# A change to a kernel

A Trainium2 kernel in Tile for eight cores. Each change is traced through the code before it is run; then its result is given, and at the end why.

## The inputs

From the reference program:

~~~python
kernel_name = 'mk_vit_tower_d1_tok_img1024_r4_5c4c7e'
~~~

The reference program's inputs, by name, type and shape, before any split over the cores:

~~~text
x: bfloat16 [64, 3, 224, 224]
L0_tok_W: bfloat16 [768, 256]
L0_attn_Wq_down: bfloat16 [256, 1024]
L0_attn_Wk_down: bfloat16 [256, 1024]
L0_attn_Wv_down: bfloat16 [256, 1024]
L0_attn_Wq_up_c: bfloat16 [64, 8]
L0_attn_Wq_up_e: bfloat16 [64, 8]
L0_attn_Wk_up_c: bfloat16 [64, 8]
L0_attn_Wk_up_e: bfloat16 [64, 8]
L0_attn_Wv_up: bfloat16 [64, 16]
L0_attn_Wc: bfloat16 [256, 256]
L0_ffn_w1: bfloat16 [1024, 256]
L0_ffn_b1: bfloat16 [1024]
L0_ffn_w2: bfloat16 [256, 1024]
L0_ffn_b2: bfloat16 [256]
~~~

## The kernel

This version passes the check below.

~~~python
from contextlib import ExitStack
import numpy as np
import ml_dtypes
import concourse.bass as bass
from concourse import mybir
from concourse.replica_groups import get_cc_xor_peer_info
BF = mybir.dt.bfloat16
FH = mybir.dt.float16
F32 = mybir.dt.float32
ACTF = mybir.ActivationFunctionType
ALU = mybir.AluOpType
AX = mybir.AxisListType
T = 196
NI = 8
PAIR = 2 * T
NG = NI // 2
LAG = 7
NTOK = NI * T
TT = 112
EPS = 1e-5
SHIFT = 36.0
M_MAX = 3.0e4
L_HI = float(np.exp(80.0))
L_LO = float(np.exp(-74.0))
def input_shard_spec():
    return {"x": (("core_a", "core_b", "hbm"), None, None, None)}
def _constants():
    bf = ml_dtypes.bfloat16
    ident = np.eye(128, dtype=np.float32)
    q = np.arange(128)[:, None]
    k = np.arange(128)[None, :]
    mask = np.where(k > q, -1e30, 0.0).astype(np.float32)
    mask4 = np.tile(mask, (1, 4))
    sel = np.zeros((128, 4, 128), np.float32)
    for g in range(4):
        for t in range(4):
            sel[32 * g + t, t, :] = -1.0
    gm = np.zeros((128, 128), np.float32)
    for g in range(4):
        b = 32 * g
        for d in range(8):
            gm[b + d, b + d] = 1.0
            for src in (8, 16):
                for dst in (8, 16):
                    gm[b + src + d, b + dst + d] = 1.0
    ones = np.full((128, 128), 1.0 / 256, np.float32)
    cen = np.zeros((128, 2, 256), np.float32)
    for c in range(2):
        for p in range(128):
            cen[p, c, :] = -1.0 / 256
            cen[p, c, c * 128 + p] += 1.0
    gneg = np.zeros((128, 128), np.float32)
    for g in range(4):
        gneg[32 * g : 32 * g + 32, 32 * g + 24] = -0.5
    bfc = np.concatenate([ident, mask4, ones, cen.reshape(128, -1), gneg], axis=1).astype(bf)
    fhc = np.concatenate([sel.reshape(128, -1), gm, ident], axis=1).astype(np.float16)
    inv = 1.0 / 10000.0 ** (np.arange(0, 8, 2, dtype=np.float32) / 8)
    fr = np.arange(T, dtype=np.float32)[:, None] * inv[None, :]
    emb = np.concatenate([fr, fr], axis=-1).T
    slot = np.concatenate([np.ones((8, T)), np.cos(emb), np.sin(emb), np.zeros((8, T))], axis=0)
    row24 = (np.arange(128) % 32 == 24).astype(np.float32)[:, None]
    tab = np.concatenate([np.tile(np.tile(slot, (4, 1)), (1, 2)), row24], axis=1).astype(np.float32)
    return bfc, fhc, tab
def kernel(tc, ins, outs):
    nc = tc.nc
    out = outs[0]
    x = ins["x"]
    bfc_np, fhc_np, tab_np = _constants()
    fhc_d = nc.inline_tensor(fhc_np, name="fhc")
    bfc_d = nc.inline_tensor(bfc_np, name="bfc")
    tab_d = nc.inline_tensor(tab_np, name="ropetab")
    with (
        tc.tile_pool(name="const", bufs=1) as cp,
        tc.tile_pool(name="wk", bufs=2) as wk,
        tc.tile_pool(name="dram", bufs=1, space=bass.MemoryType.DRAM) as dp,
        tc.tile_pool(name="mm", bufs=4, space=bass.MemoryType.PSUM) as mm,
        tc.tile_pool(name="sps", bufs=2, space=bass.MemoryType.PSUM) as sps,
    ):
        su_cm = tc.tile_pool(name="setup", bufs=1)
        su = su_cm.__enter__()
        nc.scalar.preload_act_table_set("natural_log_exp_and_others")
        xs = []
        def load_x(g, engs):
            t = su.tile([96, 14, 224], BF, name="xs", bufs=2)
            for k in range(6):
                engs[k % len(engs)].dma_start(
                    out=t[16 * k : 16 * k + 16],
                    in_=x[2 * g + k // 3, k % 3].rearrange("(py i) w -> i py w", i=16),
                )
            xs.append(t)
        hsc = [dp.tile([96, 3136], BF, name=f"scr{g}") for g in range(NG)]
        xtok = []
        wd = {}
        def permute_x(g):
            xp = su.tile([96, 3136], BF, name="xp", bufs=2)
            xpv = xp[:].rearrange("p (j py px) -> p j py px", j=16, py=14)
            xsv = xs[g][:].rearrange("p py (px j) -> p j py px", j=16)
            if g == 0:
                nc.vector.tensor_copy(xpv[:, :, 0:9], xsv[:, :, 0:9])
                nc.scalar.copy(xpv[:, :, 9:14], xsv[:, :, 9:14])
            else:
                for j in range(0, 16, 8):
                    nc.vector.tensor_copy(xpv[:, j : j + 8], xsv[:, j : j + 8])
            nc.sync.dma_start(out=hsc[g][:], in_=xp[:])
            if g == 0:
                load_wd("v", nc.sync)
            t = su.tile([98, 4, 768], BF, name="xtok", bufs=2)
            nc.sync.dma_start(
                out=t[:], in_=hsc[g][:].rearrange("p f -> (p f)").rearrange("(a p f) -> p a f", a=4, f=768)
            )
            xtok.append(t)
        ET = mybir.EngineType
        order = ExitStack()
        order.enter_context(tc.manual_schedule(engines={ET.PE, ET.Activation, ET.DVE, ET.Pool, ET.SP}))
        load_x(0, (nc.sync, nc.scalar))
        bfc = cp.tile([128, bfc_np.shape[1]], BF, name="bfc")
        nc.scalar.dma_start(out=bfc[:], in_=bfc_d[:])
        ident = bfc[:, 0:128]
        mask4 = bfc[:, 128:640]
        ones = bfc[:, 640:768]
        cen = bfc[:, 768:1280].rearrange("p (c f) -> p c f", c=2)
        gneg = bfc[:, 1280:1408]
        us = su.tile([128, 48], BF, name="us")
        uo = 0
        uoff = {}
        for n in ("q_up_c", "q_up_e", "k_up_c", "k_up_e", "v_up"):
            w = ins[f"L0_attn_W{n}"]
            d = w.shape[1]
            uoff[n] = uo
            nc.gpsimd.dma_start(out=us[:, uo : uo + d], in_=w[:, :].unsqueeze(0).to_broadcast([2, 64, d]))
            uo += d
        def load_wd(n, eng):
            wd[n] = su.tile([128, 2, 1024], BF, name=f"wd{n}")
            eng.dma_start(out=wd[n][:], in_=ins[f"L0_attn_W{n}_down"].rearrange("(k p) h -> p k h", p=128))
        load_wd("q", nc.scalar)
        permute_x(0)
        load_wd("k", nc.scalar)
        wtok = cp.tile([128, 6, 256], BF, name="wtok")
        nc.scalar.dma_start(out=wtok[:], in_=ins["L0_tok_W"].rearrange("(k p) h -> p k h", p=128))
        fhc = cp.tile([128, fhc_np.shape[1]], FH, name="fhc")
        nc.scalar.dma_start(out=fhc[:], in_=fhc_d[:])
        sel = fhc[:, 0:512].rearrange("p (t k) -> p t k", t=4)
        gmat = fhc[:, 512:640]
        identh = fhc[:, 640:768]
        tabt = cp.tile([128, PAIR + 1], F32, name="tab")
        nc.scalar.dma_start(out=tabt[:], in_=tab_d[:])
        tab = tabt[:, 0:PAIR]
        kone = tabt[:, PAIR : PAIR + 1]
        load_x(1, (nc.sync,))
        wc = cp.tile([128, 2, 256], BF, name="wc")
        w1n = su.tile([128, 8, 256], BF, name="w1n")
        w2n = su.tile([128, 2, 1024], BF, name="w2n")
        b1b = cp.tile([128, 8], BF, name="b1b")
        b1 = cp.tile([128, 8], F32, name="b1")
        b2 = cp.tile([128, 256], BF, name="b2")
        def late_loads():
            load_x(2, (nc.sync,))
            permute_x(1)
            load_x(3, (nc.sync,))
            nc.sync.dma_start(out=wc[:], in_=ins["L0_attn_Wc"].rearrange("(k p) h -> p k h", p=128))
            nc.sync.dma_start(out=w1n[:], in_=ins["L0_ffn_w1"].rearrange("(k p) d -> p k d", p=128))
            nc.sync.dma_start(out=w2n[:], in_=ins["L0_ffn_w2"].rearrange("(k p) h -> p k h", p=128))
            with nc.allow_non_contiguous_dma(reason="small bias"):
                nc.sync.dma_start(out=b1b[:], in_=ins["L0_ffn_b1"].rearrange("(k p) -> p k", p=128))
            nc.sync.dma_start(out=b2[:], in_=ins["L0_ffn_b2"].rearrange("(o d) -> o d", o=1).to_broadcast([128, 256]))
        u = {}
        for n in "qk":
            ut = cp.tile([128, 64], BF, name=f"u{n}")
            nc.gpsimd.memset(ut[:], 0.0)
            c0, e0 = uoff[f"{n}_up_c"], uoff[f"{n}_up_e"]
            for hh in range(2):
                rows = slice(64 * hh, 64 * hh + 64)
                o = 32 * hh
                nc.gpsimd.tensor_copy(ut[rows, o : o + 8], us[rows, c0 : c0 + 8])
                nc.gpsimd.tensor_copy(ut[rows, o + 8 : o + 16], us[rows, e0 : e0 + 8])
                e = us[rows, e0 : e0 + 8].rearrange("p (i two) -> p i two", two=2)
                r = ut[rows, o + 16 : o + 24].rearrange("p (i two) -> p i two", two=2)
                nc.gpsimd.tensor_scalar(r[:, :, 0], e[:, :, 1], -1.0, None, ALU.mult)
                nc.gpsimd.tensor_copy(r[:, :, 1], e[:, :, 0])
            u[n] = ut
        ut = cp.tile([128, 32], BF, name="uv")
        nc.gpsimd.memset(ut[:], 0.0)
        for hh in range(2):
            rows = slice(64 * hh, 64 * hh + 64)
            nc.gpsimd.tensor_copy(ut[rows, 16 * hh : 16 * hh + 16], us[rows, uoff["v_up"] : uoff["v_up"] + 16])
        u["v"] = ut
        eps = cp.tile([128, 1], F32, name="eps")
        nc.gpsimd.memset(eps[:], EPS)
        nshift = cp.tile([128, 1], F32, name="nshift")
        nc.gpsimd.memset(nshift[:], -SHIFT)
        onec = cp.tile([128, 1], F32, name="onec")
        nc.gpsimd.memset(onec[:], 1.0)
        vaug = [cp.tile([128, 2, 16, 17], BF, name=f"vaug{i}") for i in range(NI)]
        for i in range(NI):
            nc.gpsimd.memset(vaug[i][:, :, :, 16], 1.0)
        rcall = cp.tile([128, NG, 2, 2, 16], F32, name="rcall")
        nc.gpsimd.memset(rcall[:], 1.0)
        qas = [cp.tile([128, 4, PAIR], FH, name=f"qa{g}") for g in range(NG)]
        kas = [cp.tile([128, 4, PAIR], FH, name=f"ka{g}") for g in range(NG)]
        hts = [cp.tile([128, 2, PAIR], BF, name=f"ht{g}") for g in range(NG)]
        h1t = cp.tile([128, 2, NTOK], BF, name="h1t")
        z2t = cp.tile([128, 2, NTOK], BF, name="z2t")
        wf = {}
        for n, width in (("q", 64), ("k", 64), ("v", 32)):
            wdt = su.tile([128, 8, 256], BF, name="wdt", bufs=2)
            for i in range(2):
                ps = mm.tile([128, 8, 128], BF, name="mmt", tag="mm")
                for j in range(8):
                    nc.tensor.transpose(ps[:, j, :], wd[n][:, i, j * 128 : (j + 1) * 128], ident)
                (nc.scalar.copy if i else nc.vector.tensor_copy)(wdt[:, :, i * 128 : (i + 1) * 128], ps[:])
            wf[n] = cp.tile([128, 2, 8 * width], FH, name=f"wf{n}")
            for i in range(2):
                ps = mm.tile([128, 512], F32, name="mmt", tag="mm")
                for j in range(8):
                    nc.tensor.matmul(
                        ps[:, j * width : (j + 1) * width],
                        wdt[:, j, i * 128 : (i + 1) * 128],
                        u[n][:],
                        start=True,
                        stop=True,
                    )
                nc.scalar.activation(
                    wf[n][:, i, :], ps[:, 0 : 8 * width], ACTF.Copy, scale=0.25 if n == "q" else 1.0
                )
        w1t = cp.tile([128, 2, 1024], BF, name="w1t")
        w2t = cp.tile([128, 8, 256], BF, name="w2t")
        alpha1 = cp.tile([128, 8], F32, name="alpha1")
        alpha2 = cp.tile([128, 2], F32, name="alpha2")
        def binarize():
            nc.gpsimd.tensor_copy(b1[:], b1b[:])
            nc.vector.tensor_reduce(alpha1[:], w1n[:], AX.X, ALU.add, apply_absolute_value=True)
            nc.vector.tensor_scalar(alpha1[:], alpha1[:], 1.0 / 256, None, ALU.mult)
            yield
            nc.vector.tensor_reduce(alpha2[:], w2n[:], AX.X, ALU.add, apply_absolute_value=True)
            nc.vector.tensor_scalar(alpha2[:], alpha2[:], 1.0 / 1024, None, ALU.mult)
            yield
            s1 = su.tile([128, 8, 256], BF, name="s1")
            s2 = su.tile([128, 2, 1024], BF, name="s2")
            for i in range(2):
                nc.scalar.activation(s1[:, 4 * i : 4 * i + 4], w1n[:, 4 * i : 4 * i + 4], ACTF.Sign)
                yield
                nc.scalar.activation(s2[:, i], w2n[:, i], ACTF.Sign)
                yield
            yield
            for i in range(2):
                nc.vector.tensor_scalar(s2[:, i, :], s2[:, i, :], alpha2[:, i : i + 1], None, ALU.mult)
            for i in range(2):
                yield
                ps = mm.tile([128, 8, 128], BF, name="mmt", tag="mm")
                for j in range(8):
                    nc.tensor.transpose(ps[:, j, :], s1[:, j, i * 128 : (i + 1) * 128], ident)
                nc.vector.tensor_copy(w1t[:, i, :], ps[:].rearrange("p j f -> p (j f)"))
                ps = mm.tile([128, 8, 128], BF, name="mmt", tag="mm")
                for j in range(8):
                    nc.tensor.transpose(ps[:, j, :], s2[:, i, j * 128 : (j + 1) * 128], ident)
                nc.vector.tensor_copy(w2t[:, :, i * 128 : (i + 1) * 128], ps[:])
        def layernorm(src, n, zdst, stage=False):
            hc = []
            sq = wk.tile([128, 2, PAIR], BF, name="sq", bufs=2)
            for m in range(2):
                ps = mm.tile([128, 512], F32, name="mmt", tag="mm")
                for c in range(2):
                    nc.tensor.matmul(
                        ps[:, 0:n], cen[:, c, m * 128 : (m + 1) * 128], src(c), start=(c == 0), stop=(c == 1)
                    )
                if stage:
                    c = wk.tile([128, PAIR], BF, name="hc", bufs=4)
                    nc.vector.tensor_copy(c[:, 0:n], ps[:, 0:n])
                    nc.vector.tensor_tensor(sq[:, m, 0:n], c[:, 0:n], c[:, 0:n], op=ALU.mult)
                    ps = c
                else:
                    nc.scalar.activation(sq[:, m, 0:n], ps[:, 0:n], ACTF.Square)
                hc.append(ps)
            yield
            var = mm.tile([128, 512], F32, name="mmt", tag="mm")
            for m in range(2):
                nc.tensor.matmul(var[:, 0:n], ones, sq[:, m, 0:n], start=(m == 0), stop=(m == 1))
            rstd = wk.tile([128, PAIR], F32, name="rstd", bufs=2)
            nc.scalar.activation(rstd[:, 0:n], var[:, 0:n], ACTF.Ln, bias=eps[:])
            nc.scalar.activation(rstd[:, 0:n], rstd[:, 0:n], ACTF.Exp, scale=-0.5)
            for m in range(2):
                nc.vector.tensor_tensor(zdst[:, m, 0:n], hc[m][:, 0:n], rstd[:, 0:n], op=ALU.mult)
        def front(g):
            qa, ka, ht = qas[g], kas[g], hts[g]
            xt = wk.tile([128, 6, PAIR], BF, name="xt", bufs=1)
            for fp in range(3):
                yield
                ps = mm.tile([128, 2, PAIR], BF, name="mmt", tag="mm")
                for f2 in range(2):
                    f = 2 * fp + f2
                    for a in range(4):
                        nc.tensor.transpose(
                            ps[:, f2, a * 98 : (a + 1) * 98],
                            xtok[g][:, a, f * 128 : (f + 1) * 128],
                            ident[0:98, 0:98],
                        )
                (nc.vector.tensor_copy if fp == 1 else nc.scalar.copy)(xt[:, 2 * fp : 2 * fp + 2, :], ps[:])
            for m in range(2):
                yield
                ps = mm.tile([128, 512], F32, name="mmt", tag="mm")
                for f in range(6):
                    nc.tensor.matmul(
                        ps[:, 0:PAIR], wtok[:, f, m * 128 : (m + 1) * 128], xt[:, f, :], start=(f == 0), stop=(f == 5)
                    )
                nc.scalar.copy(ht[:, m, :], ps[:, 0:PAIR])
            zt = wk.tile([128, 2, PAIR], FH, name="zt", bufs=2)
            yield
            yield from layernorm(lambda c: ht[:, c, :], PAIR, zt)
            kt = wk.tile([128, 4, PAIR], FH, name="kt", bufs=2)
            def kq(t):
                ps = sps.tile([128, 2, 512], F32, name="s", tag="s")
                for i, n in enumerate("kq"):
                    for c in range(2):
                        nc.tensor.matmul(
                            ps[:, i, 0:PAIR], wf[n][:, c, t * 128 : (t + 1) * 128], zt[:, c, :], start=(c == 0), stop=(c == 1)
                        )
                for i, dst in enumerate((kt, qa)):
                    nc.vector.tensor_tensor(dst[:, t, :], ps[:, i, 0:PAIR], tab, op=ALU.mult)
            prs = {}
            def gsum(t):
                ps = mm.tile([128, 512], F32, name="mmt", tag="mm")
                nc.tensor.matmul(ps[:, 0:PAIR], gmat, kt[:, t, :], start=True, stop=True)
                nc.scalar.activation(ka[:, t, :], ps[:, 0:PAIR], ACTF.Identity, bias=kone)
                tmp = wk.tile([128, PAIR], BF, name="tmp", bufs=2)
                prs[t] = wk.tile([128, PAIR], BF, name="pr", bufs=4)
                if t % 2:
                    nc.gpsimd.tensor_tensor(tmp[:], qa[:, t, :], ka[:, t, :], op=ALU.add)
                    nc.gpsimd.tensor_tensor(prs[t][:], tmp[:], qa[:, t, :], op=ALU.mult)
                else:
                    nc.vector.tensor_tensor(tmp[:], qa[:, t, :], ka[:, t, :], op=ALU.add)
                    nc.vector.tensor_tensor(prs[t][:], tmp[:], qa[:, t, :], op=ALU.mult)
            def mrow(t):
                ps = mm.tile([128, 512], F32, name="mmt", tag="mm")
                nc.tensor.matmul(ps[:, 0:PAIR], gneg, prs[t][:], start=True, stop=True)
                nc.vector.scalar_tensor_tensor(
                    qa[:, t, :], ps[:, 0:PAIR], -M_MAX, qa[:, t, :], op0=ALU.max, op1=ALU.add
                )
            def vproj(im):
                va = vaug[2 * g + im]
                o = im * T
                ps = mm.tile([128, 2, 256], F32, name="mmt", tag="mm")
                for kk, (k0, kn) in enumerate(((0, 128), (128, 68))):
                    for c in range(2):
                        nc.tensor.matmul(
                            ps[0:kn, kk, :], zt[:, c, o + k0 : o + k0 + kn], wf["v"][:, c, :], start=(c == 0), stop=(c == 1)
                        )
                    nc.scalar.copy(va[0:kn, kk, :, 0:16], ps[0:kn, kk, :].rearrange("p (h d) -> p h d", h=16))
            yield
            kq(0)
            yield
            kq(1)
            gsum(0)
            yield
            kq(2)
            gsum(1)
            yield
            kq(3)
            mrow(0)
            yield
            gsum(2)
            vproj(0)
            yield
            gsum(3)
            mrow(1)
            yield
            vproj(1)
            mrow(2)
            yield
            mrow(3)
            yield
        def row_max(g, im):
            qa, ka, o = qas[g], kas[g], im * T
            mr = wk.tile([128, 2, 4, 32], FH, name="mr", bufs=1)
            nc.gpsimd.memset(mr[:], 0.0)
            for gp in range(2):
                s = sps.tile([128, 2, 512], F32, name="s", tag="s")
                for a in range(2):
                    nc.tensor.matmul(s[:, a, :], ident, mask4, start=True, stop=False, skip_group_check=True)
                for t in range(4):
                    for a in range(2):
                        r = slice(32 * (2 * gp + a), 32 * (2 * gp + a) + 32)
                        nc.tensor.matmul(
                            s[:, a, t * 128 : (t + 1) * 128], qa[r, t, o : o + 128], ka[r, t, o : o + 128],
                            start=False, stop=True, skip_group_check=True,
                        )
                nc.vector.reduce_max(
                    mr[:, 0, 2 * gp : 2 * gp + 2, 0:4], s[:].rearrange("p a (t k) -> p a t k", t=4), axis=AX.X
                )
                for tp in range(2):
                    s = sps.tile([128, 2, 512], F32, name="s", tag="s")
                    for t2 in range(2):
                        t = 2 * tp + t2
                        for a in range(2):
                            r = slice(32 * (2 * gp + a), 32 * (2 * gp + a) + 32)
                            nc.tensor.matmul(
                                s[0:68, a, t2 * T : (t2 + 1) * T], qa[r, t, o + 128 : o + T], ka[r, t, o : o + T],
                                start=(t2 == 0), stop=False, skip_group_check=True,
                            )
                    for a in range(2):
                        nc.tensor.matmul(
                            s[0:68, a, 0 : 2 * T].rearrange("p (t k) -> p t k", t=2)[:, :, 128:T],
                            ident[0:68, 0:68],
                            mask4[0:68].rearrange("p (t k) -> p t k", t=4)[:, 0:2, 0:68],
                            start=False, stop=True, skip_group_check=True,
                        )
                    nc.vector.reduce_max(
                        mr[0:68, 1, 2 * gp : 2 * gp + 2, 2 * tp : 2 * tp + 2],
                        s[0:68, :, 0 : 2 * T].rearrange("p a (t k) -> p a t k", t=2),
                        axis=AX.X,
                    )
            mt = wk.tile([128, T], FH, name="mt", bufs=1)
            ps = mm.tile([128, 1024], FH, name="mmt", tag="mm")
            nc.tensor.transpose(ps[:, 0:128], mr[:, 0].rearrange("p g t -> p (g t)"), identh)
            nc.tensor.transpose(ps[:, 128:T], mr[0:68, 1].rearrange("p g t -> p (g t)"), identh[0:68, 0:68])
            nc.vector.tensor_copy(mt[:], ps[:, 0:T])
            return mt
        def attend(g, im, yt, exact):
            qa, ka, va, o = qas[g], kas[g], vaug[2 * g + im], im * T
            if exact:
                mt = row_max(g, im)
            bias = {} if exact else {"bias": nshift[:]}
            p0 = wk.tile([128, 2, 2, 2, 2, T], BF, name="p0", bufs=2)
            p1 = wk.tile([128, 2, 2, 4, 68], BF, name="p1", bufs=2)
            def scores(kn, k0, gp, ts, width, pv, n):
                s = sps.tile([128, 2, 512], F32, name="s", tag="s")
                for i, t in enumerate(ts):
                    rs = [slice(32 * (2 * gp + a), 32 * (2 * gp + a) + 32) for a in range(2)]
                    for a in range(2):
                        nc.tensor.matmul(
                            s[0:kn, a, i * width : (i + 1) * width], ka[rs[a], t, o + k0 : o + k0 + kn],
                            qa[rs[a], t, o + k0 : o + T], start=(i == 0), stop=not exact, skip_group_check=True,
                        )
                    for a in range(2 if exact else 0):
                        nc.tensor.matmul(
                            s[0:kn, a, i * width : (i + 1) * width], sel[rs[a], t, 0:kn], mt[rs[a], k0:T],
                            start=False, stop=True, skip_group_check=True,
                        )
                kw = dict(bias)
                if kw:
                    kw["bias"] = nshift[0:kn]
                nc.scalar.activation(
                    pv, s[0:kn, :, 0 : len(ts) * width].rearrange("p a (t k) -> p a t k", t=len(ts)), ACTF.Exp, **kw
                )
                pm = pv.rearrange("p a t k -> p (a t) k")[:, :, 0:kn]
                nc.gpsimd.affine_select(
                    pm, pm, pattern=[[0, 2 * len(ts)], [1, kn]], compare_op=ALU.is_ge, fill=0.0, base=0,
                    channel_multiplier=-1,
                )
            for gp in range(2):
                for tp in range(2):
                    scores(128, 0, gp, (2 * tp, 2 * tp + 1), T, p0[:, gp, tp], 4)
                    yield
                scores(68, 128, gp, (0, 1, 2, 3), 68, p1[0:68, gp], 8)
                yield
            yb = wk.tile([128, 2, 256], BF, name="yb", bufs=2)
            for qt, (q0, qn) in enumerate(((0, 128), (128, 68))):
                if qt:
                    yield
                ps = mm.tile([128, 512], F32, name="mmt", tag="mm")
                yv = ps[:, 0:272].rearrange("p (h d) -> p h d", d=17)
                for h in range(16):
                    if h and h % (8 >> qt) == 0:
                        yield
                    t, gr = h // 4, h % 4
                    pk0 = p0[:, gr // 2, t // 2, gr % 2, t % 2, q0 : q0 + qn]
                    nc.tensor.matmul(yv[0:qn, h, :], pk0, va[:, 0, h, :], start=True, stop=(qt == 0), skip_group_check=True)
                    if qt == 1:
                        nc.tensor.matmul(
                            yv[0:qn, h, :], p1[0:68, gr // 2, gr % 2, t, :], va[0:68, 1, h, :], start=False, stop=True, skip_group_check=True
                        )
                rc = rcall[0:qn, g, im, qt, :]
                nc.vector.reciprocal(rc, yv[0:qn, :, 16])
                nc.vector.tensor_tensor(
                    yb[0:qn, qt, :].rearrange("p (h d) -> p h d", h=16),
                    yv[0:qn, :, 0:16],
                    rc.unsqueeze(2).to_broadcast([qn, 16, 16]),
                    op=ALU.mult,
                )
            yield
            ps = mm.tile([128, 2, 512], BF, name="mmt", tag="mm")
            for c in range(2):
                nc.tensor.transpose(ps[:, c, 0:128], yb[:, 0, c * 128 : (c + 1) * 128], ident)
                nc.tensor.transpose(ps[:, c, 128:T], yb[0:68, 1, c * 128 : (c + 1) * 128], ident[0:68, 0:68])
            nc.scalar.copy(yt[:, :, o : o + T], ps[:, :, 0:T])
        def post(g, yt):
            gs = slice(g * PAIR, (g + 1) * PAIR)
            for m in range(2):
                if m:
                    yield
                ps = mm.tile([128, 512], F32, name="mmt", tag="mm")
                for c in range(2):
                    nc.tensor.matmul(
                        ps[:, 0:PAIR], wc[:, c, m * 128 : (m + 1) * 128], yt[:, c, :], start=(c == 0), stop=(c == 1)
                    )
                nc.vector.tensor_tensor(h1t[:, m, gs], ps[:, 0:PAIR], hts[g][:, m, :], op=ALU.add)
            yield
            yield from layernorm(lambda c: h1t[:, c, gs], PAIR, z2t[:, :, gs], True)
            yield
        def run(gen, n=None):
            for _ in range(1000 if n is None else n):
                if next(gen, run) is run:
                    return False
            return True
        def chain(*gens):
            for gen in gens:
                yield from gen
        def nothing():
            yield
        def steps(gen, n):
            for _ in range(n):
                run(gen, 1)
                yield
        bz = binarize()
        def xload(g):
            permute_x(g)
            yield
        ps = mm.tile([128, 512], F32, name="mmt", tag="mm")
        for _ in range(14):
            nc.tensor.matmul(ps[:], ident, mask4, start=True, stop=True)
        fronts = [front(g) for g in range(NG)]
        yts = [wk.tile([128, 2, PAIR], BF, name="yt", bufs=4) for g in range(NG)]
        first = attend(0, 0, yts[0], False)
        for slot in range(LAG * (NG - 1) + 20):
            if slot == 4:
                late_loads()
            for g in range(2, NG):
                if slot == LAG * (g - 2) + 9:
                    run(xload(g))
            for g in range(NG):
                if slot >= LAG * g:
                    run(fronts[g], 1)
            if slot >= LAG * (NG - 1) + 10 and slot % 2:
                run(first, 1)
        for g in range(NG):
            run(fronts[g])
        side = nothing()
        tail = None
        for i in range(NI):
            g, im = divmod(i, 2)
            att = attend(g, im, yts[g], False) if i else first
            extra = []
            if im == 0 and g > 0:
                extra.append(post(g - 1, yts[g - 1]))
            extra.append(steps(bz, 2))
            if i:
                run(att, 1)
                run(side, 1)
            for k in range(5 if i else 1):
                run(att, 1)
                if tail is not None:
                    run(tail, 1)
                run(side, 1)
            if tail is not None:
                run(tail)
            run(side)
            side = chain(*extra)
            tail = att
        run(side)
        run(bz)
        run(tail)
        run(post(NG - 1, yts[NG - 1]))
        order.close()
        okt = wk.tile([128, NG * 64], F32, name="okt", bufs=1)
        okl = wk.tile([128, NG * 64], F32, name="okl", bufs=1)
        rcf = rcall[:].rearrange("p g i q h -> p (g i q h)")
        nc.vector.tensor_scalar(okt[:], rcf, 1.0 / L_HI, None, ALU.is_ge)
        nc.vector.tensor_scalar(okl[:], rcf, 1.0 / L_LO, None, ALU.is_le)
        nc.vector.tensor_tensor(okt[:], okt[:], okl[:], op=ALU.mult)
        okm = wk.tile([128, 1], F32, name="okm", bufs=1)
        nc.vector.tensor_reduce(okm[:], okt[:], AX.X, ALU.min)
        okp = mm.tile([128, 512], F32, name="mmt", tag="mm")
        nc.tensor.matmul(okp[0:1, 0:1], onec[:], okm[:], start=True, stop=True)
        oki = wk.tile([1, 1], mybir.dt.int32, name="oki", bufs=1)
        nc.vector.tensor_copy(oki[:], okp[0:1, 0:1])
        good = nc.values_load(oki[0:1, 0:1], min_val=0, max_val=128)
        with tc.If(good < 128):
            for g in range(NG):
                yt = wk.tile([128, 2, PAIR], BF, name="yt", bufs=4)
                for im in range(2):
                    run(attend(g, im, yt, True))
                run(post(g, yt))
        su_cm.__exit__(None, None, None)
        fp_cm = tc.tile_pool(name="ffn", bufs=1)
        fp = fp_cm.__enter__()
        NA = NTOK // TT
        pieces = [(0, 4), (4, 8), (8, 12), (12, 14)]
        every = [fp.tile([TT, 8, b - a, 256], BF, name=f"every{i}") for i, (a, b) in enumerate(pieces)]
        mine = [fp.tile([TT, b - a, 256], BF, name=f"mine{i}") for i, (a, b) in enumerate(pieces)]
        ov = out.rearrange("b t d -> (b t) d").rearrange("(r s) d -> r s d", r=8)
        with tc.collective(
            replica_groups=[list(range(8))], shared_outs=[e[:] for e in every], sems=len(pieces)
        ) as cc:
            for pi, (a0, a1) in enumerate(pieces):
                f0, n = a0 * TT, (a1 - a0) * TT
                gt = fp.tile([128, 8, 448], BF, name="gt", bufs=1)
                for j in range(8):
                    ps = mm.tile([128, 512], F32, name="mmt", tag="mm")
                    for c in range(2):
                        nc.tensor.matmul(
                            ps[:, 0:n], w1t[:, c, j * 128 : (j + 1) * 128], z2t[:, c, f0 : f0 + n], start=(c == 0), stop=(c == 1)
                        )
                    nc.scalar.activation(
                        gt[:, j, 0:n], ps[:, 0:n], ACTF.Gelu, bias=b1[:, j : j + 1], scale=alpha1[:, j : j + 1]
                    )
                na = a1 - a0
                gv = gt[:, :, 0:n].rearrange("p j (s a) -> p j s a", a=na)
                hv = h1t[:, :, f0 : f0 + n].rearrange("p c (s a) -> p c s a", a=na)
                for a in range(na):
                    ps = mm.tile([128, 512], F32, name="mmt", tag="mm")
                    for c in range(2):
                        nc.tensor.matmul(
                            ps[0:TT, c * 128 : (c + 1) * 128],
                            hv[:, c, :, a],
                            ident,
                            start=(c == 0),
                            stop=False,
                            skip_group_check=True,
                        )
                    for j in range(8):
                        nc.tensor.matmul(
                            ps[0:TT, 0:256], gv[:, j, :, a], w2t[:, j, :], start=False, stop=(j == 7), skip_group_check=True
                        )
                    nc.vector.tensor_tensor(mine[pi][:, a, :], ps[0:TT, 0:256], b2[0:TT, :], op=ALU.add)
                for arm in tc.SwitchCoreId([mybir.EngineType.Pool], n=128):
                    r = arm.logical % 8
                    if r:
                        nc.gpsimd.memset(every[pi][:, 1:8].rearrange("p r a d -> p (r a d)"), 0.0)
                        to = get_cc_xor_peer_info(arm.logical, r)
                        cc.remote_dma(
                            every[pi][:, r], mine[pi][:], remote_sem=cc.sems[pi],
                            pid=to.peer_pid, routing_id=to.peer_routing_id, dma_engine_mask=to.peer_dma_mask,
                        )
                    else:
                        if pi == 0:
                            cc.wait_entry_barrier(synchronizes=[e[:] for e in every])
                        total = sum(get_cc_xor_peer_info(arm.logical + k, k).peer_dma_mask.bit_count() for k in range(1, 8))
                        cc.wait_inc(cc.sems[pi], total, acquire=[every[pi][:]])
                nc.sync.dma_start(
                    out=ov[0, f0 : f0 + n].rearrange("(p a) d -> p (a d)", p=TT),
                    in_=mine[pi][:].rearrange("p a d -> p (a d)"),
                )
                for lo, hi in ((1, 4), (4, 8)):
                    nc.sync.dma_start(
                        out=ov[lo:hi, f0 : f0 + n].rearrange("r (p a) d -> p r (a d)", p=TT),
                        in_=every[pi][:, lo:hi].rearrange("p r a d -> p r (a d)"),
                    )
        fp_cm.__exit__(None, None, None)
~~~

## The check

Each version is built for the chip and then run in the instruction-level simulator with its race detector on. The run must end, and the outputs must be finite and agree with the reference within bounds. A version can fail by a data race, a semaphore race, a deadlock, NaN or inf, wrong values, a read of memory that it has not written, or a refusal by the build. The simulator fills memory that was never written with NaN and refuses most reads of bytes that still belong to an earlier tile. Tile gives a tile its slot at its first write; tiles of one tag take their slots in the order in which the code first writes them, while other ready work may be reordered; a deadlock over slots is found when the kernel is built. The race detector takes semaphore waits and drains, with what follows from them, as order. Queue order serves between TensorE's matmuls and transposes, except in the row-tile case below; on another engine it does not order a compute instruction's write after an earlier compute instruction's read, whatever the distance. It also counts as data races, when nothing orders them, two engines on one PSUM bank and 32-partition quadrant, reads included; two matmuls from different row tiles of one tiling mode into one bank and quadrant; and two Pool instructions in which different Q7 cores both read or both write the same 16 partitions, the cores being counted from each operand's start partition. A wait on an engine's compute instruction covers its earlier compute instructions. Most reads of SBUF or PSUM bytes last written under another tensor's name are refused, padding included.

## Change 1, to the kernel above

~~~diff
--- before.py
+++ after.py
@@ -529,32 +529,32 @@
             for g in range(NG):
                 if slot >= LAG * g:
                     run(fronts[g], 1)
+            if slot >= LAG * 2 and slot % 3 == 0:
+                run(bz, 1)
             if slot >= LAG * (NG - 1) + 10 and slot % 2:
                 run(first, 1)
         for g in range(NG):
             run(fronts[g])
         side = nothing()
-        tail = None
+        done = tail = None
         for i in range(NI):
             g, im = divmod(i, 2)
             att = attend(g, im, yts[g], False) if i else first
-            extra = []
-            if im == 0 and g > 0:
-                extra.append(post(g - 1, yts[g - 1]))
-            extra.append(steps(bz, 2))
-            if i:
+            for k in range(6 if i else 2):
                 run(att, 1)
-                run(side, 1)
-            for k in range(5 if i else 1):
-                run(att, 1)
+                if k == 1:
+                    if done is not None:
+                        run(done)
+                    if im == 0 and g > 0:
+                        side = chain(side, post(g - 1, yts[g - 1]))
+                    side = chain(side, steps(bz, 1))
                 if tail is not None:
                     run(tail, 1)
-                run(side, 1)
-            if tail is not None:
-                run(tail)
-            run(side)
-            side = chain(*extra)
-            tail = att
+                if k > 1:
+                    run(side, 2 if k > 3 else 1)
+            done, tail = tail, att
+        run(tail, 1)
+        run(done)
         run(side)
         run(bz)
         run(tail)
~~~

### Trace

1. Hunks in order.
 - Front loop: adds `if slot >= LAG * 2 and slot % 3 == 0: run(bz, 1)`, which moves `binarize` steps early (`alpha1`, `alpha2`, `s1`, `s2`, tag "mm", `w1t`, `w2t`).
 - `done = tail = None`: adds a third stage for the image before the tail.
 - Image loop: `range(6 if i else 2)` attend steps. At `k == 1`, `run(done)` and the chaining of `post(g - 1, ...)` and one `bz` step onto `side`. The side runs once for k = 2, 3 and twice for k = 4, 5.
 - The full `run(tail)` and `run(side)` at the end of each trip are removed, and `done, tail = tail, att` replaces them.
 - After the loop: `run(tail, 1)`, `run(done)`. Buffers touched: `p0`, `p1`, `yb` (2 each), `yts`, `h1t`, `z2t`, tags "mm" and "s".

2. Segments of `attend(..., False)`. Six yields follow the six `scores` calls. The AV part yields at h = 8 for qt 0 (7th), at `if qt: yield` (8th), at h = 4, 8, 12 for qt 1 (9th to 11th), and before the final transposes (12th). That makes 13 segments. Only segment 13 runs `nc.scalar.copy(yt[:, :, o : o + T], ps[:, :, 0:T])`, with o = 0 for im 0 and o = 196 for im 1.

3. Early `bz`. LAG is 7, so the condition holds at slots 15, 18, 21, 24, 27, 30, 33, 36 and 39 of range(41), giving nine runs. `w1n` and `w2n` are loaded by `late_loads()` at slot 4, so the DMAs precede the first reads in program order. `binarize` yields after alpha1, after alpha2, four times in the Sign loop, once bare, and then before each of two transpose blocks. Nine yields give ten segments. Segment 9, with the first transposes, lands at slot 39; `s1` and `s2` were written in segments 3 to 6, and `s2` was scaled in place by `alpha2` in segment 8. Segment 10 is left for `steps(bz, 1)`. Producers precede readers.

4. Does the early transpose block exhaust the four "mm" slots? Within segment 9 each `ps` is filled and copied out before the next one is needed. `layernorm` can hold two `hc` tiles across its yield, and `first` holds no AV tile yet: it runs at slots 31, 33, 35, 37 and 39, five segments, all scores. At most two held plus one or two transient tiles fit in four. No cycle closes here.

5. Progress of `first`. Five segments before the loop, then two at i = 0 give seven. At i = 0 `tail` is None and the side is not run, because k reaches only 1. End of trip: done = None, tail = first. `side` is chain(nothing, steps).

6. Trip i = 1 (g = 0, im = 1). att1 gets k = 0..5, so six segments: all scores. `first`, as tail, gets six segments, 8 to 13, and its copy into `yts[0][:, :, 0:196]` is done. Side: at k = 1 another `steps(bz, 1)` is chained. The chain then has yields from nothing, steps and steps, three in all. k = 2 and 3 use one each; at k = 4 the first run takes the third and the next exhausts it. So `side` is empty by the end of trip 1. End of trip: done = first, tail = att1, with att1 at 6 of 13.

7. Trip i = 2 (g = 1, im = 0). k = 0: att2 segment 1, att1 segment 7. k = 1: att2 segment 2, then `run(done)`, where done is `first`, already finished. Next `if im == 0 and g > 0: side = chain(side, post(g - 1, yts[g - 1]))` chains `post(0, yts[0])`, and att1 does segment 8. k = 2: att2 segment 3, att1 segment 9, then `run(side, 1)`.

8. What does that side step read? The old side is exhausted, so the chain enters `post(0, yts[0])` at once. It issues `nc.tensor.matmul(ps[:, 0:PAIR], wc[...], yt[:, c, :], ...)` with the whole 392-column row as moving operand. Has anyone written columns 196..391 of `yts[0]`? Their only writer outside the If is att1's segment 13. att1 reaches segment 12 at k = 5 of trip 2 and runs segment 13 in `run(done)` at k = 1 of trip 3. So the read is issued before its only producer.

9. Could anything postpone the read or supply the bytes? The block is under `tc.manual_schedule` for PE, Activation, DVE, Pool and SP, so written order rules on these engines. Tile derives read-after-write from accesses already traced; the later ACT copy becomes a write after this read, not its producer. `yts` are created by `wk.tile` without a memset, and the slot is given at the copy of image 0, which covers only 0:196. The second half is therefore unwritten under that name. The suspicion does not close: PE reads unwritten SBUF.

10. Does the old order show what was lost? Before, in trip 2 `run(tail)` finished att1 at the end of the trip, and `side = chain(*extra)` was assigned after it, so post(0) first ran in trip 3. The new code keeps the condition `im == 0` but completes each image one trip later. The mistake repeats at i = 4 and i = 6 for groups 1 and 2. Group 3 is safe, since `run(post(NG - 1, ...))` comes after `run(tail)`.

11. Remaining places. `p0`/`p1`: att2 first writes its pair in trip 2. Image 0's reads ended with segment 12 in trip 1, so two buffers serve; image i - 2 always passes segment 12 in trip i - 1. `yb`: image i - 1 first writes it in segment 8, at k = 1, after `run(done)` has issued image i - 2's last reads. Two buffers serve.

12. "mm" in the image loop: the tail keeps one `yv` tile across yields. `post` reads its projection `ps` into `h1t` in the segment that fills it, and `layernorm` with stage=True copies each centred `ps` to SBUF `hc` within its segment, so it holds none across a yield. Four slots suffice. The epilogue `run(tail, 1)`, `run(done)`, `run(side)`, `run(bz)`, `run(tail)` finishes att6, then att7, and leaves no generator half run.

13. Which face does the fault show? The bytes are fresh memory filled with NaN, read by a matmul before any write. The NaN in `h1t` would follow from that read, and LayerNorm would carry it on. The cause met first is the uninitialised read itself, certain on every schedule because PE order is fixed. No race precedes it, and no slot cycle was found. The forecast is a failure by reading unwritten memory in `post(0, yts[0])` during trip 2, with NaN as the alternative label.

Verdict before the run: it reads memory that it has not written, or goes out of bounds (chance of passing: 3 in 100).

### Result

The version read memory that it had not written, or went out of bounds.

~~~text
concourse.bass_interp.WorkerFailure: Worker process crashed during simulation: 1 (exit code 1), 2 (exit code 1), 3 (exit code 1), 4 (exit code 1), 5 (exit code 1), 6 (exit code 1), 7 (exit code 1), 8 (exit code 1)
Worker 1 raised RuntimeError: Attempt to read data for sbuf tensor yt_371 (id: 63) accessed memory that's partially uninitialized
(The other workers' errors are in this exception's `raised`, and on stderr.)
~~~

## Trying a fix

Step 8 found it: the partially uninitialized `yt_371` is a `yts` tile whose columns 196..391 `post` reads one trip early. Which group 371 denotes is not printed. Groups 1 and 2 slip alike, so the condition itself must move to the odd trip, after `run(done)`.

~~~diff
--- before.py
+++ after.py
@@ -546,5 +546,5 @@
                     if done is not None:
                         run(done)
-                    if im == 0 and g > 0:
+                    if im == 1 and g > 0:
                         side = chain(side, post(g - 1, yts[g - 1]))
                     side = chain(side, steps(bz, 1))
~~~

At trips 3, 5 and 7 `run(done)` finishes images 1, 3 and 5 just before `post` for groups 0, 1 and 2 is chained, so both halves are written. Each `post` has five segments and six side runs follow in the trip; `run(side)` takes any rest. It holds no PSUM tile across a yield, so four "mm" slots still suffice. The remaining risk is a fault hidden behind the early crash, perhaps from the early `binarize` steps. Chance of passing: 92 in 100.

The patched version passed the check.

The run confirms that chaining `post` at odd trips satisfies the check with the early `binarize` and the three-stage pipeline kept; it was not run on a chip. The patch cures the fault: each chained `post` now follows the `run(done)` that fills its second half. It gives up only the start of `post` in trips 2, 4 and 6, and no other place needs mending. No hunk was tested alone.

## Why change 1 failed

The rule that decides the case is that a matmul's read needs an earlier write of all its bytes; it comes from the check and the message. Before the change, `run(tail)` finished image 1 at the end of trip 2, ahead of `side = chain(*extra)`, so the same condition `im == 0` first ran `post(0)` in trip 3.

By the code a chip would be harmed (not run): the matmul precedes its producer, so images 1, 3 and 5 would take leftover SBUF bytes.

The trace in hindsight. Steps 7 and 8 decided it, with the segment counts of steps 2, 5 and 6; recounted, they hold. Step 10 is right that the fault recurs at i = 4 and 6, but "completes each image one trip later" is false for image 0, which still finishes in trip 1, and for image 7, which finishes after the loop in both versions. Step 11's "image i - 1 first writes it in segment 8, at k = 1" fails for image 0 too, whose segment 8 comes at k = 0 of trip 1; its conclusion on `yb` stands. Step 9 left to `manual_schedule` that written order rules; the message fits it. The message also settles step 13's alternative: the read was refused before NaN could spread. The patched version keeps the early `bz` and the pipeline and passed, which supports the conclusions of steps 4, 11 and 12.

To carry over. When a change defers a generator's last segment by a loop trip, recount for each consumer queued in the loop whether the step that starts it still follows the segment that writes its input, for the last-written half too.
